# A change to a kernel

A Trainium2 kernel in raw Bass. Each change is traced through the code before it is run; then its result is given, and at the end why.

## The inputs

From the reference program:

~~~python
kernel_name = 'mk_perceiver_d2_seqx_r4_a83f61'
~~~

The reference program's inputs, by name, type and shape:

~~~text
x: float32 [16, 64, 256]
ctx_1024: float32 [16, 1601, 256]
mask_B_ik0: int32 [16]
mask_Bx1xSxS2_fk0: float32 [16, 1, 64, 1601]
L0_xattn_Wq: float32 [256, 256]
L0_xattn_Wk: float32 [256, 256]
L0_xattn_Wv: float32 [256, 256]
L0_xattn_Wo: float32 [256, 256]
L0_attn_time_decay: float32 [256]
L0_attn_time_first: float32 [256]
L0_attn_Wk_t: float32 [256, 256]
L0_attn_Wv_t: float32 [256, 256]
L0_attn_Wr_t: float32 [256, 256]
L0_attn_Wk_c: float32 [1024, 256]
L0_attn_Wv_c: float32 [256, 1024]
L0_attn_Wr_c: float32 [256, 256]
L0_attn_ln1_g: float32 [256]
L0_attn_ln1_b: float32 [256]
L0_attn_ln2_g: float32 [256]
L0_attn_ln2_b: float32 [256]
L0_attn_mix_k: float32 [256]
L0_attn_mix_v: float32 [256]
L0_attn_mix_r: float32 [256]
L0_attn_cmix_k: float32 [256]
L0_attn_cmix_r: float32 [256]
L0_ffn_Wr: float32 [256, 8]
L0_ffn_W1: float32 [8, 256, 1024]
L0_ffn_b1: float32 [8, 1024]
L0_ffn_W2: float32 [8, 1024, 256]
L0_ffn_b2: float32 [8, 256]
L1_xattn_Wq: float32 [256, 256]
L1_xattn_bq: float32 [256]
L1_xattn_Wk: float32 [256, 256]
L1_xattn_bk: float32 [256]
L1_xattn_Wv: float32 [256, 256]
L1_xattn_bv: float32 [256]
L1_xattn_Wo: float32 [256, 256]
L1_xattn_bo: float32 [256]
L1_attn_Wq: float32 [256, 256]
L1_attn_Wk: float32 [256, 128]
L1_attn_Wv: float32 [256, 128]
L1_attn_Wo: float32 [256, 256]
L1_attn_lambda_q1: float32 [8]
L1_attn_lambda_k1: float32 [8]
L1_attn_lambda_q2: float32 [8]
L1_attn_lambda_k2: float32 [8]
L1_attn_rms_w: float32 [16]
L1_ffn_w_router: float32 [256]
L1_ffn_w_block: float32 [256, 256]
~~~

## The kernel

This version passes the check below. Parts that the changes do not touch are left out, as marked.

~~~python
from contextlib import ExitStack
import numpy as np
import concourse.bass as bass
from concourse import mybir
F32 = mybir.dt.float32
F32R = mybir.dt.float32r
ACT = mybir.ActivationFunctionType
ALU = mybir.AluOpType
AX = mybir.AxisListType
P = 128
NB, T, D, KEYS = 16, 64, 256, 1601
TOK = NB * T
NT = TOK // P
HALVES = D // P
BANK = 512
# ... lines 16 to 24 left out
    parts = []
    def put(name, a):
        a = np.asarray(a, np.float32)
        full = np.zeros((P, a.shape[1]), np.float32)
        full[:a.shape[0]] = a
        CONST[name] = (sum(x.shape[1] for x in parts), a.shape[1])
        parts.append(full)
# ... lines 32 to 51 left out
    return np.concatenate(parts, axis=1)
CONSTANTS = shape_constants()
class Chip:
    def __init__(self, nc):
        self.nc, self.used = nc, []
    def sem(self, name):
        self.used.append(self.nc.alloc_semaphore(name))
        return self.used[-1]
# ... lines 60 to 62 left out
        self.used = []
def after(eng, sem, count):
    if not isinstance(count, int) or count > 0:
        eng.wait_ge(sem, count)
def counted(eng, sem):
    at = [0]
    def link(ins):
        at[0] += 1
        ins.then_inc(sem, 1)
        eng.wait_ge(sem, at[0])
    return link
def split_products(nc, out, stat, mov, start, stop):
    (sh, sl), (mh, ml) = stat, mov
    nc.tensor.matmul(out, sh, mh, start=start, stop=False)
    nc.tensor.matmul(out, sh, ml, start=False, stop=False)
    return nc.tensor.matmul(out, sl, mh, start=False, stop=stop)
# ... lines 79 to 81 left out
        block = ctx.enter_context(nc.Block())
        @block.sync
        def _(sp):
            sp.dma_start(chip.x[:, :, :], dram["x"].rearrange("n p c -> p n c")).then_inc(loaded, 16)
            sp.dma_start(chip.const[:, :], dram["constants"]).then_inc(loaded, 16)
            sp.wait_ge(loaded, 32)
def norm_stage(nc, chip, x, y, yT, weights, affine=None, twice=False, more_sync=None, more_pool=None, tag=""):
    with ExitStack() as ctx:
        def sb(name, shape, dt=F32):
            return ctx.enter_context(nc.sbuf_tensor(name + tag, shape, dt))
        def sem(name):
            return chip.sem(name + tag)
# ... lines 94 to 97 left out
        chain, var_ready, std_ready, y_ready = (
            sem("norm_" + n) for n in ("chain", "var_ready", "std_ready", "y_ready"))
        turned, loaded = sem("norm_turned"), sem("norm_loaded")
        block = ctx.enter_context(nc.Block())
        rounds = [(x, y), (y, z)] if twice else [(x, y)]
        @block.sync
        def _(sp):
            for tile, view in weights:
                sp.dma_start(tile, view).then_inc(loaded, 16)
            if more_sync is not None:
                more_sync(sp)
            if weights:
                sp.wait_ge(loaded, 16 * len(weights))
        if more_pool is not None:
            @block.gpsimd
            def _(pool):
                more_pool(pool, loaded)
# ... lines 115 to 158 left out
def chan(w):
    return w.rearrange("(c p) n -> p c n", p=P)
# ... lines 161 to 164 left out
        block = ctx.enter_context(nc.Block())
        @block.sync
        def _(sp):
            cross.load(sp, 0, 2)
            cross.load(sp, 0, 3)
# ... lines 170 to 178 left out
        def _(dve):
            for h in range(HALVES):
                for q in range(2):
                    dve.wait_ge(done, 2 * h + q + 1)
                    nc.vector.tensor_scalar(qT[:, h, BANK * q:BANK * q + BANK], ps[2 * h + q][:, :],
                                            bq[:, h:h + 1], scale, ALU.add, ALU.mult)
        @block.scalar
        def _(act):
            for s in cross.stack:
                for j in range(4):
                    nc.scalar.activation(s[96:P, j, :], chip.cst("one")[96:P, :].to_broadcast([PW, KPAD]), ACT.Copy)
        @block.gpsimd
        def _(pool):
            cross.split(pool, 0, 2)
            cross.split(pool, 0, 3)
class Cross:
    def __init__(self, nc, chip, ctx, ctxT, tag):
        def sb(name, shape, dt=F32):
            return ctx.enter_context(nc.sbuf_tensor(name + tag, shape, dt))
        self.nc, self.ctxT = nc, ctxT
# ... lines 199 to 213 left out
        w, cols = self.width(j), slice(BANK * j, BANK * j + self.width(j))
# ... lines 215 to 250 left out
    RING = 3
# ... lines 252 to 256 left out
        def sb(name, shape, dt=F32):
            return ctx.enter_context(nc.sbuf_tensor(name + tag, shape, dt))
        def sem(name):
            return chip.sem(name + tag)
# ... lines 261 to 266 left out
        parts = sb("max_parts", [P, 4, 4])
# ... lines 268 to 285 left out
        block = ctx.enter_context(nc.Block())
        def even(chunk):
            return cross.width(chunk) + (cross.width(chunk) & 1)
        def rows(tile):
            return min(P, KEYS - P * tile)
# ... lines 291 to 631 left out
        ones = ctx.enter_context(nc.sbuf_tensor("ones" + tag, [1, P], F32))
        block = ctx.enter_context(nc.Block())
# ... lines 634 to 655 left out
def rwkv_stage(nc, chip, dram, tag):
    F = 4 * D
    FC = F // P
    with ExitStack() as ctx:
        def sb(name, shape, dt=F32):
            return ctx.enter_context(nc.sbuf_tensor(name + tag, shape, dt))
        y, shifted = sb("y", [P, NT, D]), sb("shifted", [P, HALVES, NB, T + 1])
        cols = {n: sb(n, [P, HALVES]) for n in ("ln1_g", "ln1_b", "ln2_g", "ln2_b", "time_first")}
# ... lines 664 to 668 left out
            def _(dve):
                nc.vector.memset(shifted[:, :, :, 0:1], 0.0)
# ... lines 671 to 677 left out
        norm_stage(nc, chip, chip.x, y, target, weights, affine=(cols["ln1_g"], cols["ln1_b"]), twice=True, tag=tag)
# ... lines 679 to 684 left out
        now, before = shifted[:, h, :, 1:T + 1], shifted[:, h, :, 0:T]
# ... lines 686 to 688 left out
def time_mix(nc, chip, y, shifted, mixes, first, wt, tag):
    EPS = 1e-8
    with ExitStack() as ctx:
        def sb(name, shape, dt=F32):
            return ctx.enter_context(nc.sbuf_tensor(name + tag, shape, dt))
        def sem(name):
            return chip.sem(name + tag)
        rest = sb("rest", [P, 5, HALVES])
        mixed, part = [sb(f"mixed{i}", [P, HALVES, TOK]) for i in range(3)], sb("part", [P, NB, T])
# ... lines 698 to 703 left out
        chain, mixed_ready, projected, kept = sem("chain"), sem("mixed_ready"), sem("projected"), sem("kept")
# ... lines 705 to 708 left out
        block = ctx.enter_context(nc.Block())
# ... lines 710 to 712 left out
        def _(dve):
# ... lines 714 to 764 left out
            for q in range(NT // 2):
                dve.wait_ge(wkv_turned, q + 1)
                rows = y[:, 2 * q:2 * q + 2, :]
                nc.vector.tensor_tensor(rows, rows, ps[q][:, :].rearrange("p (a c) -> p a c", c=D), ALU.add)
        @block.tensor
        def _(pe):
            for i, n in enumerate(("Wk_t", "Wv_t", "Wr_t")):
                pe.wait_ge(mixed_ready, i + 1)
                for h in range(HALVES):
                    for q in range(2):
                        bank = 4 * (i % 2) + 2 * h + q
# ... lines 776 to 790 left out
        def _(act):
            for i in range(3):
                for h in range(HALVES):
                    for q in range(2):
                        act.wait_ge(projected, 4 * i + 2 * h + q + 1)
                        nc.scalar.activation(kvr[i][:, h, BANK * q:BANK * q + BANK],
                                             ps[4 * (i % 2) + 2 * h + q][:, :],
                                             ACT.Sigmoid if i == 2 else ACT.Copy).then_inc(kept, 1)
            for h in range(HALVES):
                for t, before, f, after in ((e, e_in, ACT.Exp, e_out), (gap, gap_in, ACT.Exp, gap_out),
# ... lines 801 to 804 left out
                    nc.scalar.activation(t[:, :], t[:, :], f).then_inc(after, 1)
def channel_mix(nc, chip, y, shifted, mixes, wrc, wkc, wvc, tag):
    FC = wvc.shape[1]
    with ExitStack() as ctx:
        def sb(name, shape, dt=F32):
            return ctx.enter_context(nc.sbuf_tensor(name + tag, shape, dt))
        def sem(name):
            return chip.sem(name + tag)
        rest, part = sb("crest", [P, 5, HALVES]), sb("cpart", [P, NB, T])
        mixed = [sb(f"cmixed{i}", [P, HALVES, TOK]) for i in range(2)]
        hidden, gate = sb("hidden", [P, FC, TOK]), sb("gate", [P, NT, D])
        pk = [ctx.enter_context(nc.psum_tensor(f"ck{i}{tag}", [P, BANK], F32)) for i in range(4)]
        pv = [ctx.enter_context(nc.psum_tensor(f"cv{i}{tag}", [P, BANK], F32)) for i in range(4)]
        chain, mixed_ready, up, relu, squared = (sem("cchain"), sem("cmixed_ready"), sem("up"), sem("relu"),
                                                 sem("squared"))
        gated, gate_ready, down = sem("gated"), sem("gate_ready"), sem("down")
        block = ctx.enter_context(nc.Block())
        @block.vector
        def _(dve):
# ... lines 824 to 830 left out
            for n in range(NT):
                dve.wait_ge(gate_ready, n // 2 + 1)
                dve.wait_ge(down, 2 * (n // 2) + 2)
# ... lines 834 to 837 left out
        def _(pe):
            pe.wait_ge(mixed_ready, 1)
            for q in range(2):
                for f in range(FC):
# ... lines 842 to 847 left out
                    ins.then_inc(up, 1)
# ... lines 849 to 855 left out
            for n in range(NT):
                if n % 4 == 0:
                    pe.wait_ge(squared, FC * (n // 4 + 1))
                pe.wait_ge(gate_ready, n // 2 + 1)
                for f in range(FC):
                    ins = nc.tensor.matmul(pv[n // 2][:, D * (n % 2):D * (n % 2) + D], hidden[:, f, P * n:P * n + P],
                                           wvc[:, f, :], start=f == 0, stop=f == FC - 1)
                ins.then_inc(down, 1)
        @block.scalar
        def _(act):
            for u in range(2 * FC):
                act.wait_ge(up, u + 1)
                q, f = u // FC, u % FC
                nc.scalar.activation(hidden[:, f, BANK * q:BANK * q + BANK], pk[u % 4][:, :], ACT.Relu).then_inc(relu, 1)
            for i in range(4):
                act.wait_ge(gated, i + 1)
                nc.scalar.activation(gate[:, 2 * i:2 * i + 2, :], pv[i][:, :].rearrange("p (a c) -> p a c", c=D),
                                     ACT.Sigmoid).then_inc(gate_ready, 1)
        @block.gpsimd
        def _(pool):
            for u in range(2 * FC):
# ... lines 877 to 1093 stand in the diff
    with ExitStack() as ctx:
        def sb(name, shape, dt=F32):
            return ctx.enter_context(nc.sbuf_tensor(name + tag, shape, dt))
        def sem(name):
            return chip.sem(name + tag)
        yT, wo = sb("yT", [P, HALVES, TOK]), sb("wo", [P, HALVES, D])
        wq, wk, wv = sb("wq", [P, HALVES, 2 * D]), sb("wk", [P, HALVES, D]), sb("wv", [P, HALVES, P])
        lam, gain = sb("lam", [P, 4, HD]), sb("gain", [P, 2 * HD])
        with nc.sbuf_tensor("y" + tag, [P, NT, D], F32) as y:
            def all_rows(a):
                return a.rearrange("(o d) -> o d", o=1).to_broadcast([P, a.shape[0]])
            weights = [(wq[:, :, :], chan(dram["dWq"])), (wk[:, :, :], chan(dram["dWk"])),
                       (wv[:, :, :], chan(dram["L1_attn_Wv"])), (wo[:, :, :], chan(dram["dWo"])),
                       (gain[:, :], all_rows(dram["L1_attn_rms_w"]))]
            weights += [(lam[:, i, :], all_rows(dram["L1_attn_lambda_" + n])) for i, n in
                        enumerate(("q1", "k1", "q2", "k2"))]
# ... lines 1110 to 1113 left out
        with ExitStack() as c2:
            twice = c2.enter_context(nc.sbuf_tensor("twice" + tag, [P, HALVES, NB, 2, T], F32))
# ... lines 1116 to 1119 left out
            chain, projected, rotated, v_done, lam_in, lam_out, doubled = [
# ... lines 1121 to 1124 left out
            def _(pool):
                for c in range(HALVES):
                    src = yT[:, c, :].rearrange("p (b t) -> p b t", t=T)
                    for a in range(2):
                        nc.gpsimd.tensor_copy(twice[:, c, :, a, :], src).then_inc(doubled, 1)
            @block.tensor
            def _(pe):
                for i in range(3):
                    for q in range(2):
                        for sw in range(2):
                            bank = (4 * i + 2 * q + sw) % 8
# ... lines 1136 to 1153 left out
            def _(dve):
# ... lines 1155 to 1157 left out
                nc.vector.tensor_reduce(ls[:, 0:2], lp[:, :, :], AX.X, ALU.add).then_inc(lam_in, 1)
                for i in range(3):
                    for q in range(2):
                        bank = (4 * i + 2 * q) % 8
# ... lines 1162 to 1179 left out
            def _(act):
                act.wait_ge(lam_in, 1)
                nc.scalar.activation(ls[:, 0:2], ls[:, 0:2], ACT.Exp).then_inc(lam_out, 1)
# ... lines 1183 to 1188 left out
        with ExitStack() as c3:
            sq = c3.enter_context(nc.sbuf_tensor("sq" + tag, [P, NB, P], F32))
            ms = c3.enter_context(nc.sbuf_tensor("ms" + tag, [P, ALL], F32))
            pt = [c3.enter_context(nc.psum_tensor(f"ht{i}{tag}", [P, BANK], F32)) for i in range(4)]
            chain, squared, mean_ready, root, normed, turned = [
# ... lines 1194 to 1208 left out
            def _(dve):
# ... lines 1210 to 1219 left out
                nc.vector.tensor_tensor(groups(heads), groups(heads), gain[:, :].rearrange(
                    "p (o d) -> p o d", o=1).to_broadcast([P, ALL, 2 * HD]), ALU.mult).then_inc(normed, 1)
            @block.tensor
            def _(pe):
                pe.wait_ge(normed, 1)
                for b in range(NB):
                    ins = nc.tensor.transpose(pt[b // 4][:, P * (b % 4):P * (b % 4) + P], heads[:, b, :], chip.ident)
                    if b % 4 == 3:
                        ins.then_inc(turned, 1)
        output_stage(nc, chip, qT, wo, None, None, 0, tag)
def causal_maps(nc, chip, qT, kT, v, heads, unit_weight, tag):
    U, KV, HD = 16, 8, 8
    with ExitStack() as ctx:
        def sb(name, shape, dt=F32):
            return ctx.enter_context(nc.sbuf_tensor(name + tag, shape, dt))
        def sem(name):
            return chip.sem(name + tag)
# ... lines 1237 to 1243 left out
        pt = [ctx.enter_context(nc.psum_tensor(f"dt{i}{tag}", [P, BANK], F32)) for i in range(2)]
        po = [ctx.enter_context(nc.psum_tensor(f"do{i}{tag}", [P, BANK], F32)) for i in range(2)]
        blocks_ready, scored, shifted, exp_done, waits_passed = (sem("blocks_ready"), sem("scored"), sem("shifted"),
# ... lines 1247 to 1249 left out
        block = ctx.enter_context(nc.Block())
        def wide(a):
            return a.rearrange("p (u o) -> p u o", o=1).to_broadcast([P, U, T])
        def bodies(eng, body):
            body(0, 0)
            body(1, 1)
            with eng.Fori(1, NB // 2) as i:
                body(2 * i, 0)
                body(2 * i + 1, 1)
# ... lines 1259 to 1262 left out
            def passed(sem_, count):
                pool.wait_ge(sem_, count)
                pool.sem_inc(waits_passed, 1)
# ... lines 1266 to 1303 left out
            def body(b, par):
                scores(b, par)
                if known(b, 1):
                    values(b - 1, 1 - par)
# ... lines 1308 to 1315 left out
            def body(b, par):
                act.wait_ge(shifted, b + 1)
                nc.scalar.activation(sc[par][:, :, :], sc[par][:, :, :], ACT.Exp).then_inc(exp_done, 1)
                if known(b, 1):
                    move(b - 1, 1 - par)
# ... lines 1321 to 1348 left out
            def body(b, par):
                take(b, par)
                if known(b, 2):
                    keep(b - 2, par)
                if known(b, 1):
                    weigh(b - 1, 1 - par)
# ... lines 1355 to 1358 left out
def depths_stage(nc, chip, dram, tag):
    KEPT = float(int(T * 0.75))
    with ExitStack() as ctx:
        def sb(name, shape, dt=F32):
            return ctx.enter_context(nc.sbuf_tensor(name + tag, shape, dt))
        def sem(name):
            return chip.sem(name + tag)
        y, yT, w, wr = sb("y", [P, NT, D]), sb("yT", [P, HALVES, TOK]), sb("w", [P, HALVES, D]), sb("wr", [P, D])
# ... lines 1367 to 1374 left out
        chain, own_ready, spread, projected, gelus = [sem(n) for n in ("fchain", "own_ready", "spread", "fprojected",
                                                                       "gelus")]
        block = ctx.enter_context(nc.Block())
        def wide(t, n):
            return t[:, :].rearrange("p (n o) -> p n o", o=1).to_broadcast([P, NT, n])
        def table(name):
            return chip.cst(name).rearrange("p (o t) -> p o t", o=1).to_broadcast([P, NT, T])
# ... lines 1382 to 1393 left out
        def _(act):
            for i in range(4):
                act.wait_ge(projected, i + 1)
                nc.scalar.activation(out[:, 2 * i:2 * i + 2, :], pm[i][:, :].rearrange("p (a c) -> p a c", c=D),
                                     ACT.Gelu_apprx_tanh).then_inc(gelus, 1)
        @block.vector
        def _(dve):
# ... lines 1401 to 1404 left out
            nc.vector.tensor_tensor(own[:, :, :], table("own_column"), wide(score, T), ALU.mult).then_inc(own_ready, 1)
# ... lines 1406 to 1423 left out
def cross_stage(nc, chip, dram, layer, tag, mask):
    with ExitStack() as ctx:
        def sb(name, shape, dt=F32):
            return ctx.enter_context(nc.sbuf_tensor(name + tag, shape, dt))
# ... lines 1428 to 1430 left out
        w_step = chip.sem("w_step" + tag)
# ... lines 1432 to 1434 left out
        with ExitStack() as ctx2:
            split = [[ctx2.enter_context(nc.sbuf_tensor(n + tag, [P, HALVES, D], F32R))
                      for n in (w + "_hi", w + "_lo")] for w in ("wk", "wv")]
            with ExitStack() as ctx3:
                y, yT, wq, wk, wv = [ctx3.enter_context(nc.sbuf_tensor(n + tag, [P, *s], F32)) for n, s in
# ... lines 1440 to 1449 left out
                def early_splits(pool, loaded):
# ... lines 1451 to 1456 left out
                    for i, (w, (hi, lo)) in enumerate(zip((wk, wv), split)):
                        nc.gpsimd.tensor_copy(hi[:, :, :], w[:, :, :]).then_inc(w_step, 1)
                        pool.wait_ge(w_step, i + 1)
# ... lines 1460 to 1462 left out
                norm_stage(nc, chip, chip.x, y, lambda h, q: yT[:, h, BANK * q:BANK * q + BANK], weights,
                           more_sync=early_loads, more_pool=early_splits, tag=tag)
# ... lines 1465 to 1470 left out
        block = ctx.enter_context(nc.Block())
        @block.sync
        def _(sp):
            sp.dma_start(out.rearrange("n p c -> p n c"), chip.x[:, :, :]).then_inc(stored, 16)
            sp.wait_ge(stored, 16)
STAGES = "ABCDEF"
def build(nc, dram, out):
    with ExitStack() as ctx:
        chip = Chip(nc)
        chip.x = ctx.enter_context(nc.sbuf_tensor("x", [P, NT, D], F32))
        chip.const = ctx.enter_context(nc.sbuf_tensor("const", list(CONSTANTS.shape), F32))
        chip.cst = lambda name: chip.const[:, CONST[name][0]:CONST[name][0] + CONST[name][1]]
        chip.ident = chip.cst("ident")
# ... lines 1484 to 1488 left out
            rwkv_stage(nc, chip, dram, "_b")
            chip.end_stage()
        if "C" in STAGES:
            experts_stage(nc, chip, dram, "_c")
            chip.end_stage()
        if "D" in STAGES:
            cross_stage(nc, chip, dram, "L1_xattn_", "_d", dram["mask"])
            chip.end_stage()
        if "E" in STAGES:
            differential_stage(nc, chip, dram, "_e")
            chip.end_stage()
        if "F" in STAGES:
            depths_stage(nc, chip, dram, "_f")
        store(nc, chip, out)
COLUMNS = ["L0_attn_" + n for n in ("ln1_g", "ln1_b", "ln2_g", "ln2_b", "time_first", "mix_k", "mix_v", "mix_r",
# ... lines 1504 to 1510 stand in the diff
            o[k] = v
    for k in ("Wk_t", "Wv_t", "Wr_t", "Wk_c", "Wv_c", "Wr_c"):
        o["L0_attn_" + k] = a["L0_attn_" + k].T
    for k in ("Wq", "Wk", "Wv", "Wo"):
        o["L1_xattn_" + k] = a["L1_xattn_" + k].T
    for n in COLUMNS:
        o[n] = a[n].reshape(HALVES, P).T
    o["L0_ffn_b1"] = a["L0_ffn_b1"].reshape(8, 8, P).transpose(0, 2, 1)
    wq = a["L1_attn_Wq"].reshape(D, 8, 2, 2, 8).transpose(0, 2, 1, 3, 4)
    wk = a["L1_attn_Wk"].reshape(D, 8, 2, 8)
    swap = [4, 5, 6, 7, 0, 1, 2, 3]
    o["dWq"] = np.concatenate([wq.reshape(D, D), wq[..., swap].reshape(D, D)], axis=1)
    o["dWk"] = np.concatenate([wk.reshape(D, P), wk[..., swap].reshape(D, P)], axis=1)
    o["dWo"] = a["L1_attn_Wo"].reshape(8, 2, 16, D).transpose(1, 0, 2, 3).reshape(D, D)
    return {k: np.ascontiguousarray(v) for k, v in o.items()}
def kernel(**inputs):
# ... lines 1527 to 1530 left out
    dram = {k: nc.dram_tensor("in_" + k, v.shape, mybir.dt.from_np(v.dtype), kind="ExternalInput").ap()
# ... lines 1532 to 1535 left out
~~~

## The check

Each version is built for the chip and then run in the instruction-level simulator with its race detector on. The run must end, and the outputs must be finite and agree with the reference within bounds. A version can fail by a data race, a semaphore race, a deadlock, NaN or inf, wrong values, a read of memory that it has not written, or a refusal by the build. The simulator fills memory that was never written with NaN and refuses most reads of bytes that still belong to an earlier tile.

## Change 1, to the kernel above

~~~diff
--- before.py
+++ after.py
@@ -877,217 +877,309 @@
                 pool.wait_ge(relu, u + 1)
                 t = hidden[:, u % FC, BANK * (u // FC):BANK * (u // FC) + BANK]
                 nc.gpsimd.tensor_tensor(t, t, t, ALU.mult).then_inc(squared, 1)
+SLOTS, E, F = 15, 8, 1024
+FC = F // P
+TABLE = {}
+def dispatch_tables():
+    r = np.arange(P)
+    parts = []
+    def put(name, a):
+        a = np.asarray(a, np.float32) * np.ones((P, 1), np.float32)
+        TABLE[name] = (sum(x.shape[1] for x in parts), a.shape[1])
+        parts.append(a)
+    put("below", r[:, None] < r[None, :])
+    put("ones", np.ones((1, P)))
+    put("steps", [[128.0 * k for k in range(E)]])
+    put("lower", [[float(k < e) for e in range(E) for k in range(E)]])
+    put("slot", [[float(s) for s in range(SLOTS)]])
+    put("expert", [[float(e) for e in range(E)]])
+    put("place", [[float(c) for c in range(BANK)]])
+    put("chunk", [[float(BANK * k) for k in range(4)]])
+    put("own_place", 128.0 * np.arange(SLOTS)[None, :] + r[:, None])
+    return np.concatenate(parts, axis=1)
+TABLES = dispatch_tables()
 def experts_stage(nc, chip, dram, tag):
-    E, F = 8, 1024
-    FC = F // P
     w1_d, w2_d, b1_d = dram["L0_ffn_W1"], dram["L0_ffn_W2"], dram["L0_ffn_b1"]
     with ExitStack() as ctx:
         def sb(name, shape, dt=F32):
             return ctx.enter_context(nc.sbuf_tensor(name + tag, shape, dt))
         def sem(name):
             return chip.sem(name + tag)
-        yh, yl = sb("y_hi", [P, HALVES, TOK], F32R), sb("y_lo", [P, HALVES, TOK], F32R)
-        gate, b2 = sb("gate", [P, NT, E]), sb("b2", [E, D])
-        w1r, w2r = sb("w1_raw", [P, HALVES, F]), sb("w2_raw", [P, FC, D])
-        b1 = [sb(f"b1_{i}", [P, FC]) for i in range(2)]
-        w1 = [[sb(f"w1_{n}{i}", [P, HALVES, F], F32R) for n in ("hi", "lo")] for i in range(2)]
-        with ExitStack() as ctx2:
-            y, yT, wr = [ctx2.enter_context(nc.sbuf_tensor(n + tag, [P, *s], F32)) for n, s in
-                         (("y", [NT, D]), ("yT", [HALVES, TOK]), ("wr", [HALVES, E]))]
-            norm_stage(nc, chip, chip.x, y, lambda h, q: yT[:, h, BANK * q:BANK * q + BANK],
-                       [(wr[:, :, :], chan(dram["L0_ffn_Wr"])), (b2[:, :], dram["L0_ffn_b2"])], tag=tag)
-            route(nc, chip, yT, yh, yl, wr, gate, b2, tag)
-        w2 = [[sb(f"w2_{n}{i}", [P, FC, D], F32R) for n in ("hi", "lo")] for i in range(2)]
-        g = [sb(f"g{i}", [P, BANK]) for i in range(2)]
-        gh = [sb(f"g_hi{i}", [P, FC, BANK], F32R) for i in range(2)]
-        gl = [sb(f"g_lo{i}", [P, FC, BANK], F32R) for i in range(2)]
-        hid = [ctx.enter_context(nc.psum_tensor(f"hid{i}{tag}", [P, BANK], F32)) for i in range(4)]
-        out = [ctx.enter_context(nc.psum_tensor(f"eo{i}{tag}", [P, BANK], F32)) for i in range(4)]
-        w1_in, w2_in, w_step, w1_ready, w2_ready, b1_in, waits_passed = (
-            sem("w1_in"), sem("w2_in"), sem("w_step"), sem("w1_ready"), sem("w2_ready"), [sem("b1_in0"), sem("b1_in1")],
-            sem("waits_passed"))
-        hid_done, gelu_done, g_hi_done, g_ready = sem("hid_done"), sem("gelu_done"), sem("g_hi_done"), sem("g_ready")
-        out_done, added = sem("out_done"), sem("added")
-        block = ctx.enter_context(nc.Block())
-        def bodies(eng, body):
-            body(0, 0)
-            with eng.Fori(0, E // 2 - 1) as i:
-                body(2 * i + 1, 1)
-                body(2 * i + 2, 0)
-            body(E - 1, 1)
-        @block.sync
-        def _(sp):
-            def body(e, par):
-                after(sp, w1_ready, e)
-                sp.dma_start(w1r[:, :, :], w1_d[bass.ds(e, 1), :, :].rearrange("a (c p) n -> p (a c) n", p=P)
-                             ).then_inc(w1_in, 16)
-                after(sp, gelu_done, 16 * (e - 1))
-                sp.dma_start(b1[par][:, :], b1_d[bass.ds(e, 1), :, :].rearrange("a p f -> p (a f)")
-                             ).then_inc(b1_in[par], 16)
-                after(sp, w2_ready, e)
-                sp.dma_start(w2r[:, :, :], w2_d[bass.ds(e, 1), :, :].rearrange("a (f p) n -> p (a f) n", p=P)
-                             ).then_inc(w2_in, 16)
-            bodies(sp, body)
-        @block.gpsimd
-        def _(pool):
-            def passed(sem_, count):
-                pool.wait_ge(sem_, count)
-                pool.sem_inc(waits_passed, 1)
-            def body(e, par):
-                passed(w1_in, 16 * e + 16)
-                if not isinstance(e, int) or e >= 2:
-                    passed(hid_done, 16 * (e - 1))
-                nc.gpsimd.tensor_copy(w1[par][0][:, :, :], w1r[:, :, :]).then_inc(w_step, 1)
-                passed(w_step, 2 * e + 1)
-                nc.gpsimd.tensor_tensor(w1[par][1][:, :, :], w1r[:, :, :], w1[par][0][:, :, :].bitcast(F32),
-                                        ALU.subtract).then_inc(w1_ready, 1)
-                passed(w2_in, 16 * e + 16)
-                if not isinstance(e, int) or e >= 2:
-                    passed(out_done, 8 * (e - 1))
-                nc.gpsimd.tensor_copy(w2[par][0][:, :, :], w2r[:, :, :]).then_inc(w_step, 1)
-                passed(w_step, 2 * e + 2)
-                nc.gpsimd.tensor_tensor(w2[par][1][:, :, :], w2r[:, :, :], w2[par][0][:, :, :].bitcast(F32),
-                                        ALU.subtract).then_inc(w2_ready, 1)
-            bodies(pool, body)
-        @block.tensor
-        def _(pe):
-            def up(e, par, part):
-                pe.wait_ge(w1_ready, e + 1)
-                for f in range(FC):
-                    u = 16 * e + FC * part + f
-                    after(pe, gelu_done, u - 3)
-                    for c in range(HALVES):
-                        cols, toks = slice(P * f, P * f + P), slice(BANK * part, BANK * part + BANK)
-                        ins = split_products(nc, hid[f % 4][:, :], (w1[par][0][:, c, cols], w1[par][1][:, c, cols]),
-                                             (yh[:, c, toks], yl[:, c, toks]), c == 0, c == 1)
-                    ins.then_inc(hid_done, 1)
-            def down(e, par, part):
-                pe.wait_ge(w2_ready, e + 1)
-                pe.wait_ge(g_ready, 16 * e + FC * part + FC)
-                for t in range(4):
-                    k = 2 * e + part
-                    pe.wait_ge(added, 4 * k + t + 1)
-                    for f in range(FC):
-                        cols = slice(P * t, P * t + P)
-                        ins = split_products(nc, out[t][:, D * part:D * part + D],
-                                             (gh[part][:, f, cols], gl[part][:, f, cols]),
-                                             (w2[par][0][:, f, :], w2[par][1][:, f, :]), f == 0, f == FC - 1)
-                    ins.then_inc(out_done, 1)
-            def body(e, par):
-                up(e, par, 0)
-                if not (isinstance(e, int) and e == 0):
-                    down(e - 1, 1 - par, 1)
-                up(e, par, 1)
-                down(e, par, 0)
-            bodies(pe, body)
-            down(E - 1, 1, 1)
-        @block.scalar
-        def _(act):
-            def body(e, par):
-                act.wait_ge(b1_in[par], 8 * (e - par) + 16)
-                for part in range(2):
-                    for f in range(FC):
-                        u = 16 * e + FC * part + f
-                        act.wait_ge(hid_done, u + 1)
-                        after(act, g_ready, u - 1)
-                        nc.scalar.activation(g[f % 2][:, :], hid[f % 4][:, :], ACT.Gelu,
-                                             bias=b1[par][:, f:f + 1]).then_inc(gelu_done, 1)
-            bodies(act, body)
-        @block.vector
-        def _(dve):
-            dve.sem_inc(added, 4)
-            def add(e, part):
-                for t in range(4):
-                    k = 2 * e + part
-                    tile = chip.x[:, 4 * part + t, :]
-                    dve.wait_ge(out_done, 4 * k + t + 1)
-                    nc.vector.scalar_tensor_tensor(tile, out[t][:, D * part:D * part + D],
-                                                   gate[:, 4 * part + t, bass.ds(e, 1)], tile, ALU.mult,
-                                                   ALU.add).then_inc(added, 1)
-            def body(e, par):
-                for part in range(2):
-                    for f in range(FC):
-                        u = 16 * e + FC * part + f
-                        dve.wait_ge(gelu_done, u + 1)
-                        nc.vector.tensor_copy(gh[part][:, f, :], g[f % 2][:, :]).then_inc(g_hi_done, 1)
-                        dve.wait_ge(g_hi_done, u + 1)
-                        nc.vector.tensor_tensor(gl[part][:, f, :], g[f % 2][:, :], gh[part][:, f, :].bitcast(F32),
-                                                ALU.subtract).then_inc(g_ready, 1)
-                    if part:
-                        add(e, 0)
-                    elif not (isinstance(e, int) and e == 0):
-                        add(e - 1, 1)
-            bodies(dve, body)
-            add(E - 1, 1)
-def route(nc, chip, yT, yh, yl, wr, gate, b2, tag):
-    E = 8
+        y, yT, wr = sb("y", [P, NT, D]), sb("yT", [P, HALVES, TOK]), sb("wr", [P, HALVES, E])
+        tables, b1, b2 = sb("tables", [P, TABLES.shape[1]]), sb("b1", [P, E, FC]), sb("b2", [E, D])
+        w2, w2_in = sb("w2", [P, E * FC, D]), sem("w2_in")
+        def load_w2(sp):
+            for e in range(E):
+                sp.dma_start(w2[:, FC * e:FC * e + FC, :],
+                             w2_d[e:e + 1, :, :].rearrange("a (f p) n -> p (a f) n", p=P)).then_inc(w2_in, 16)
+        norm_stage(nc, chip, chip.x, y, lambda h, q: yT[:, h, BANK * q:BANK * q + BANK],
+                   [(wr[:, :, :], chan(dram["L0_ffn_Wr"])), (tables[:, :], dram["dispatch_tables"]),
+                    (b2[:, :], dram["L0_ffn_b2"]), (b1[:, :, :], b1_d.rearrange("e p f -> p e f"))],
+                   more_sync=load_w2, tag=tag)
+        dispatched_experts(nc, chip, y, yT, wr, tables, b1, b2, w1_d, w2, w2_in, tag)
+def dispatched_experts(nc, chip, y, yT, wr, tables, b1, b2, w1_d, w2, w2_in, tag):
+    CHUNKS, RING = 4, 3
     with ExitStack() as ctx:
         def sb(name, shape, dt=F32):
             return ctx.enter_context(nc.sbuf_tensor(name + tag, shape, dt))
         def sem(name):
             return chip.sem(name + tag)
-        logits, key, col = sb("logits", [P, NT, E]), sb("key", [P, NT, E]), [sb(f"col{i}", [P, NT]) for i in range(3)]
-        gT = sb("gT", [E, NT, P])
-        pl = ctx.enter_context(nc.psum_tensor("pl" + tag, [P, BANK], F32))
-        pt = [ctx.enter_context(nc.psum_tensor(f"pt{i}{tag}", [P, BANK], F32)) for i in range(2)]
-        pb = [ctx.enter_context(nc.psum_tensor(f"pb{i}{tag}", [P, BANK], F32)) for i in range(4)]
-        chain, logits_done, shifted_l, exps, gate_ready, gate_turned, gate_kept, bias_done, hi_done = [
-            sem(n) for n in ("rchain", "logits_done", "shifted_l", "exps", "gate_ready", "gate_turned", "gate_kept",
-                             "bias_done", "hi_done")]
+        yh, yl = sb("y_hi", [P, NT, D], F32R), sb("y_lo", [P, NT, D], F32R)
+        lg, key, tmp = sb("logits", [P, NT, E]), sb("key", [P, NT, E]), sb("tmp", [P, NT, E])
+        top, best, total, pmax, pos = [sb(n, [P, NT]) for n in ("top", "best", "total", "pmax", "pos")]
+        used, first, before_chunk = sb("used", [P, E]), sb("first", [P, E]), sb("pos_in_chunk", [P, CHUNKS, NT])
+        upto, which, which_int = sb("upto", [P, SLOTS, E]), sb("which", [P, SLOTS]), sb("which_int", [P, SLOTS], mybir.dt.int32)
+        b1_wide, b1_slot = sb("b1_wide", [P, SLOTS, FC * E]), sb("b1_slot", [P, SLOTS, FC])
+        keyT, diag, posT = sb("keyT", [E, NT, P]), sb("diag", [P, NT, P]), sb("posT", [P, TOK])
+        perm = [sb(f"perm{i}", [P, NT // 2, BANK], F32R) for i in range(2)]
+        permT = [sb(f"permT{i}", [P, TOK], F32R) for i in range(2)]
+        ysT = sb("sortedT", [P, HALVES, SLOTS * P])
+        w1 = [sb(f"w1_{i}", [P, HALVES, F]) for i in range(RING)]
+        g = [sb(f"g{i}", [P, FC, P]) for i in range(2)]
+        o = [[sb(f"o_{n}{i}", [P, D], F32R) for n in ("hi", "lo")] for i in range(2)]
+        misc = ctx.enter_context(nc.psum_tensor("misc" + tag, [P, BANK], F32))
+        hid = [ctx.enter_context(nc.psum_tensor(f"hid{i}{tag}", [P, BANK], F32)) for i in range(2)]
+        out = ctx.enter_context(nc.psum_tensor("eo" + tag, [P, 2, D], F32))
+        comb = [ctx.enter_context(nc.psum_tensor(f"comb{i}{tag}", [P, BANK], F32)) for i in range(4)]
+        chain, hi_done, y_split = sem("chain"), sem("hi_done"), sem("y_split")
+        logits_done, shifted, exps, key_ready, counted_all = (
+            sem(n) for n in ("logits_done", "shifted", "exps", "key_ready", "counted_all"))
+        slots_ready, b1_ready, perm_ready, perm_used = (
+            sem(n) for n in ("slots_ready", "b1_ready", "perm_ready", "perm_used"))
+        key_turned, key_kept, diag_ready, pos_spread, pos_kept = (
+            sem(n) for n in ("key_turned", "key_kept", "diag_ready", "pos_spread", "pos_kept"))
+        sorted_done, sorted_kept = sem("sorted_done"), sem("sorted_kept")
+        w1_in = [sem(f"w1_in{i}") for i in range(RING)]
+        up_done, gelu_done, down_done, o_hi_done, o_ready = (
+            sem(n) for n in ("up_done", "gelu_done", "down_done", "o_hi_done", "o_ready"))
+        permT_ready, combined, added = sem("permT_ready"), sem("combined"), sem("added")
         block = ctx.enter_context(nc.Block())
-        def wide(t):
-            return t[:, :].rearrange("p (n o) -> p n o", o=1).to_broadcast([P, NT, E])
+        def table(name):
+            return tables[:, TABLE[name][0]:TABLE[name][0] + TABLE[name][1]]
+        def wide(t, n):
+            return t.rearrange("p (n o) -> p n o", o=1).to_broadcast([P, t.shape[1], n])
+        def rows(t, n):
+            return t.rearrange("p (o c) -> p o c", o=1).to_broadcast([P, n, t.shape[1]])
+        def places(k):
+            return min(BANK, SLOTS * P - BANK * k)
+        logits_bank, counts = misc[:, 0:NT * E], misc[:, NT * E:NT * E + (NT + 1) * E]
+        counts3 = counts.rearrange("p (n e) -> p n e", e=E)
+        @block.sync
+        def _(sp):
+            sp.wait_ge(slots_ready, 1)
+            for s in range(SLOTS):
+                e = sp.value_load(which_int[0:1, s:s + 1], min_val=0, max_val=E - 1)
+                after(sp, up_done, 8 * (s - RING) + 8)
+                sp.dma_start(w1[s % RING][:, :, :], w1_d[bass.ds(e, 1), :, :].rearrange("a (c p) n -> p (a c) n", p=P)
+                             ).then_inc(w1_in[s % RING], 16)
         @block.gpsimd
         def _(pool):
-            nc.gpsimd.tensor_copy(yh[:, :, :], yT[:, :, :]).then_inc(hi_done, 1)
+            nc.gpsimd.tensor_copy(yh[:, :, :], y[:, :, :]).then_inc(hi_done, 1)
             pool.wait_ge(hi_done, 1)
-            nc.gpsimd.tensor_tensor(yl[:, :, :], yT[:, :, :], yh[:, :, :].bitcast(F32), ALU.subtract)
+            nc.gpsimd.tensor_tensor(yl[:, :, :], y[:, :, :], yh[:, :, :].bitcast(F32), ALU.subtract).then_inc(y_split, 1)
         @block.tensor
         def _(pe):
+            def dispatch(k):
+                w = places(k)
+                for piece in range(2):
+                    pe.wait_ge(perm_ready, 2 * k + piece + 1)
+                    if k >= 2 and piece == 0:
+                        pe.wait_ge(sorted_kept, 2 * (k - 2) + 2)
+                    for c in range(HALVES):
+                        for i in range(NT // 2):
+                            n, bank = NT // 2 * piece + i, comb[2 * (k % 2) + c]
+                            nc.tensor.matmul(bank[:, 0:w], yh[:, n, P * c:P * c + P], perm[piece][:, i, 0:w],
+                                             start=n == 0, stop=False)
+                            ins = nc.tensor.matmul(bank[:, 0:w], yl[:, n, P * c:P * c + P], perm[piece][:, i, 0:w],
+                                                   start=False, stop=n == NT - 1)
+                        if piece == 1:
+                            ins.then_inc(sorted_done, 1)
+                        elif c == 1:
+                            ins.then_inc(perm_used, 1)
+            def up(s):
+                pe.wait_ge(w1_in[s % RING], 16 * (s // RING) + 16)
+                if s % 4 == 0:
+                    pe.wait_ge(sorted_kept, 2 * (s // 4) + 2)
+                for f in range(FC):
+                    after(pe, gelu_done, FC * (s - 1) + f + 1)
+                    for c in range(HALVES):
+                        ins = nc.tensor.matmul(hid[f // 4][:, P * (f % 4):P * (f % 4) + P],
+                                               w1[s % RING][:, c, P * f:P * f + P], ysT[:, c, P * s:P * s + P],
+                                               start=c == 0, stop=c == 1)
+                    ins.then_inc(up_done, 1)
+            def down(s, e):
+                pe.wait_ge(gelu_done, FC * s + FC)
+                after(pe, o_ready, s - 1)
+                for f in range(FC):
+                    ins = nc.tensor.matmul(out[:, s % 2, :], g[s % 2][:, f, :],
+                                           w2[:, bass.ds(e * FC + f, 1), :].rearrange("p a n -> p (a n)"),
+                                           start=f == 0, stop=f == FC - 1)
+                ins.then_inc(down_done, 1)
+            def combine(s):
+                pe.wait_ge(permT_ready, s + 1)
+                pe.wait_ge(o_ready, s + 1)
+                for n in range(NT):
+                    bank = comb[n // 2][:, D * (n % 2):D * (n % 2) + D]
+                    nc.tensor.matmul(bank, permT[s % 2][:, P * n:P * n + P], o[s % 2][0][:, :], start=False, stop=False,
+                                     skip_group_check=True)
+                    ins = nc.tensor.matmul(bank, permT[s % 2][:, P * n:P * n + P], o[s % 2][1][:, :], start=False,
+                                           stop=s == SLOTS - 1, skip_group_check=True)
+                    if s == SLOTS - 1 or n == NT - 1:
+                        ins.then_inc(combined, 1)
             for n in range(NT):
                 for c in range(HALVES):
-                    ins = nc.tensor.matmul(pl[:, E * n:E * n + E], yT[:, c, P * n:P * n + P], wr[:, c, :],
+                    ins = nc.tensor.matmul(logits_bank[:, E * n:E * n + E], yT[:, c, P * n:P * n + P], wr[:, c, :],
                                            start=c == 0, stop=c == 1)
             ins.then_inc(logits_done, 1)
-            pe.wait_ge(gate_ready, 1)
+            pe.wait_ge(key_ready, 1)
+            nc.tensor.matmul(counts[:, 0:NT * E], table("below"), key[:, :, :].rearrange("p n e -> p (n e)"),
+                             start=True, stop=False, skip_group_check=True)
             for n in range(NT):
-                ins = nc.tensor.transpose(pt[n // 4][0:E, P * (n % 4):P * (n % 4) + P], gate[:, n, :], chip.ident)
-            ins.then_inc(gate_turned, 1)
-            pe.wait_ge(gate_kept, 2)
+                left = NT - n
+                ins = nc.tensor.matmul(counts3[:, n + 1:NT + 1, :], table("ones"),
+                                       key[:, n:n + 1, :].to_broadcast([P, left, E]), start=False, stop=n == NT - 1,
+                                       skip_group_check=True)
+            ins.then_inc(counted_all, 1)
             for n in range(NT):
-                ins = nc.tensor.matmul(pb[n // 2][:, D * (n % 2):D * (n % 2) + D], gT[:, n, :], b2[:, :],
-                                       start=True, stop=True)
-            ins.then_inc(bias_done, 1)
+                ins = nc.tensor.transpose(hid[n // 4][0:E, P * (n % 4):P * (n % 4) + P], key[:, n, :], chip.ident)
+            ins.then_inc(key_turned, 1)
+            pe.wait_ge(slots_ready, 1)
+            expert = [pe.value_load(which_int[0:1, s:s + 1], min_val=0, max_val=E - 1) for s in range(SLOTS)]
+            pe.wait_ge(y_split, 1)
+            dispatch(0)
+            dispatch(1)
+            pe.wait_ge(diag_ready, 1)
+            pe.wait_ge(key_kept, 2)
+            for i in range(2):
+                ins = nc.tensor.matmul(hid[i][:, :], table("ones"),
+                                       diag[:, 4 * i:4 * i + 4, :].rearrange("p n c -> p (n c)"), start=True, stop=True)
+            ins.then_inc(pos_spread, 1)
+            dispatch(2)
+            dispatch(3)
+            pe.wait_ge(pos_kept, 2)
+            up(0)
+            pe.wait_ge(sorted_kept, 2 * CHUNKS)
+            for n in range(NT):
+                nc.tensor.matmul(comb[n // 2][:, D * (n % 2):D * (n % 2) + D], keyT[:, n, :], b2[:, :],
+                                 start=n % 2 == 0, stop=False, skip_group_check=True)
+            pe.wait_ge(w2_in, 16 * E)
+            for s in range(SLOTS):
+                if s + 1 < SLOTS:
+                    up(s + 1)
+                if s:
+                    combine(s - 1)
+                down(s, expert[s])
+            combine(SLOTS - 1)
         @block.scalar
         def _(act):
-            act.wait_ge(shifted_l, 1)
-            nc.scalar.activation(logits[:, :, :], logits[:, :, :], ACT.Exp).then_inc(exps, 1)
+            def keep_sorted(k):
+                for c in range(HALVES):
+                    act.wait_ge(sorted_done, 2 * k + c + 1)
+                    nc.scalar.activation(ysT[:, c, BANK * k:BANK * k + places(k)], comb[2 * (k % 2) + c][:, 0:places(k)],
+                                         ACT.Copy).then_inc(sorted_kept, 1)
+            def gelu(s):
+                for f in range(FC):
+                    act.wait_ge(up_done, FC * s + f + 1)
+                    if f == 0:
+                        after(act, down_done, s - 1)
+                    nc.scalar.activation(g[s % 2][:, f, :], hid[f // 4][:, P * (f % 4):P * (f % 4) + P], ACT.Gelu,
+                                         bias=b1_slot[:, s, f:f + 1]).then_inc(gelu_done, 1)
+            def keep_hi(s):
+                act.wait_ge(down_done, s + 1)
+                after(act, combined, s - 1)
+                nc.scalar.activation(o[s % 2][0][:, :], out[:, s % 2, :], ACT.Copy).then_inc(o_hi_done, 1)
+            act.wait_ge(shifted, 1)
+            nc.scalar.activation(lg[:, :, :], lg[:, :, :], ACT.Exp).then_inc(exps, 1)
+            act.wait_ge(key_turned, 1)
+            for i in range(2):
+                nc.scalar.activation(keyT[:, 4 * i:4 * i + 4, :], hid[i][0:E, :].rearrange("p (n c) -> p n c", c=P),
+                                     ACT.Copy).then_inc(key_kept, 1)
+            keep_sorted(0)
+            keep_sorted(1)
+            act.wait_ge(pos_spread, 1)
+            for i in range(2):
+                nc.scalar.activation(posT[:, BANK * i:BANK * i + BANK], hid[i][:, :], ACT.Copy).then_inc(pos_kept, 1)
+            keep_sorted(2)
+            keep_sorted(3)
+            act.wait_ge(b1_ready, 1)
+            for s in range(SLOTS):
+                gelu(s)
+                if s:
+                    keep_hi(s - 1)
+            keep_hi(SLOTS - 1)
         @block.vector
         def _(dve):
             link = counted(dve, chain)
+            def permutation(k):
+                w = places(k)
+                for piece in range(2):
+                    if k:
+                        dve.wait_ge(perm_used, k) if piece == 0 else dve.wait_ge(sorted_done, 2 * k)
+                    half = before_chunk[:, k, NT // 2 * piece:NT // 2 * piece + NT // 2]
+                    nc.vector.tensor_tensor(perm[piece][:, :, 0:w], rows(table("place")[:, 0:w], NT // 2), wide(half, w),
+                                            ALU.is_equal).then_inc(perm_ready, 1)
+            def back(s):
+                after(dve, combined, s - 1)
+                nc.vector.tensor_scalar(permT[s % 2][:, :], posT[:, :], table("own_place")[:, s:s + 1], None,
+                                        ALU.is_equal).then_inc(permT_ready, 1)
+            def keep_lo(s):
+                dve.wait_ge(o_hi_done, s + 1)
+                nc.vector.tensor_tensor(o[s % 2][1][:, :], out[:, s % 2, :], o[s % 2][0][:, :].bitcast(F32),
+                                        ALU.subtract).then_inc(o_ready, 1)
             dve.wait_ge(logits_done, 1)
-            link(nc.vector.tensor_copy(logits[:, :, :], pl[:, 0:NT * E].rearrange("p (n e) -> p n e", e=E)))
-            link(nc.vector.tensor_reduce(col[0][:, :], logits[:, :, :], AX.X, ALU.max))
-            nc.vector.tensor_tensor(logits[:, :, :], logits[:, :, :], wide(col[0]), ALU.subtract).then_inc(shifted_l, 1)
+            link(nc.vector.tensor_copy(lg[:, :, :], logits_bank.rearrange("p (n e) -> p n e", e=E)))
+            link(nc.vector.tensor_reduce(top[:, :], lg[:, :, :], AX.X, ALU.max))
+            nc.vector.tensor_tensor(lg[:, :, :], lg[:, :, :], wide(top[:, :], E), ALU.subtract).then_inc(shifted, 1)
             dve.wait_ge(exps, 1)
-            link(nc.vector.tensor_reduce(col[0][:, :], logits[:, :, :], AX.X, ALU.max))
-            link(nc.vector.tensor_reduce(col[1][:, :], logits[:, :, :], AX.X, ALU.add))
-            link(nc.vector.reciprocal(col[1][:, :], col[1][:, :]))
-            link(nc.vector.tensor_tensor(col[1][:, :], col[0][:, :], col[1][:, :], ALU.mult))
-            link(nc.vector.tensor_tensor(key[:, :, :], logits[:, :, :], wide(col[0]), ALU.is_equal))
+            link(nc.vector.tensor_reduce(top[:, :], lg[:, :, :], AX.X, ALU.max))
+            link(nc.vector.tensor_tensor(key[:, :, :], lg[:, :, :], wide(top[:, :], E), ALU.is_equal))
             link(nc.vector.tensor_tensor(key[:, :, :], key[:, :, :], chip.cst("expert_order").rearrange(
                 "p (o e) -> p o e", o=1).to_broadcast([P, NT, E]), ALU.mult))
-            link(nc.vector.tensor_reduce(col[2][:, :], key[:, :, :], AX.X, ALU.max))
-            link(nc.vector.tensor_tensor(key[:, :, :], key[:, :, :], wide(col[2]), ALU.is_equal))
-            nc.vector.tensor_tensor(gate[:, :, :], key[:, :, :], wide(col[1]), ALU.mult).then_inc(gate_ready, 1)
-            dve.wait_ge(gate_turned, 1)
-            for i in range(2):
-                nc.vector.tensor_copy(gT[:, 4 * i:4 * i + 4, :], pt[i][0:E, :].rearrange("p (a c) -> p a c", c=P)
-                                      ).then_inc(gate_kept, 1)
-            dve.wait_ge(bias_done, 1)
-            for i in range(4):
-                rows = chip.x[:, 2 * i:2 * i + 2, :]
-                nc.vector.tensor_tensor(rows, rows, pb[i][:, :].rearrange("p (a c) -> p a c", c=D), ALU.add)
+            link(nc.vector.tensor_reduce(best[:, :], key[:, :, :], AX.X, ALU.max))
+            nc.vector.tensor_tensor(key[:, :, :], key[:, :, :], wide(best[:, :], E), ALU.is_equal).then_inc(key_ready, 1)
+            link(nc.vector.tensor_reduce(total[:, :], lg[:, :, :], AX.X, ALU.add))
+            link(nc.vector.reciprocal(total[:, :], total[:, :]))
+            nc.vector.tensor_tensor(pmax[:, :], top[:, :], total[:, :], ALU.mult)
+            dve.wait_ge(counted_all, 1)
+            link(nc.vector.tensor_tensor(tmp[:, :, :], wide(counts3[:, NT, :], E), rows(table("steps"), E), ALU.is_gt))
+            link(nc.vector.tensor_reduce(used[:, :], tmp[:, :, :], AX.X, ALU.add))
+            link(nc.vector.tensor_tensor(tmp[:, :, :], rows(used[:, :], E),
+                                         table("lower").rearrange("p (e k) -> p e k", k=E), ALU.mult))
+            link(nc.vector.tensor_reduce(first[:, :], tmp[:, :, :], AX.X, ALU.add))
+            link(nc.vector.scalar_tensor_tensor(tmp[:, :, :], rows(first[:, :], NT), 128.0, counts3[:, 0:NT, :],
+                                                ALU.mult, ALU.add))
+            link(nc.vector.tensor_tensor(tmp[:, :, :], tmp[:, :, :], key[:, :, :], ALU.mult))
+            link(nc.vector.tensor_reduce(pos[:, :], tmp[:, :, :], AX.X, ALU.add))
+            link(nc.vector.tensor_tensor(upto[:, :, :], rows(first[:, :], SLOTS), wide(table("slot"), E), ALU.is_le))
+            link(nc.vector.tensor_reduce(which[:, :], upto[:, :, :], AX.X, ALU.add))
+            link(nc.vector.tensor_scalar(which[:, :], which[:, :], -1.0, None, ALU.add))
+            nc.vector.tensor_copy(which_int[:, :], which[:, :]).then_inc(slots_ready, 1)
+            link(nc.vector.tensor_tensor(before_chunk[:, :, :], rows(pos[:, :], CHUNKS), wide(table("chunk"), NT),
+                                         ALU.subtract))
+            permutation(0)
+            permutation(1)
+            nc.vector.tensor_tensor(diag[:, :, :], rows(chip.ident, NT), wide(pos[:, :], P), ALU.mult).then_inc(diag_ready, 1)
+            permutation(2)
+            permutation(3)
+            link(nc.vector.tensor_tensor(upto[:, :, :], rows(table("expert"), SLOTS), wide(which[:, :], E), ALU.is_equal))
+            for s in range(SLOTS):
+                ins = nc.vector.tensor_tensor(b1_wide[:, s, :].rearrange("p (f e) -> p f e", e=E),
+                                              upto[:, s:s + 1, :].to_broadcast([P, FC, E]),
+                                              b1[:, :, :].rearrange("p e f -> p f e"), ALU.mult)
+            link(ins)
+            nc.vector.tensor_reduce(b1_slot[:, :, :].rearrange("p s f -> p (s f)"),
+                                    b1_wide[:, :, :].rearrange("p s (f e) -> p (s f) e", e=E), AX.X,
+                                    ALU.add).then_inc(b1_ready, 1)
+            dve.wait_ge(pos_kept, 2)
+            back(0)
+            for s in range(SLOTS):
+                if s + 1 < SLOTS:
+                    back(s + 1)
+                keep_lo(s)
+            for n in range(NT):
+                dve.wait_ge(combined, SLOTS + n)
+                nc.vector.scalar_tensor_tensor(chip.x[:, n, :], comb[n // 2][:, D * (n % 2):D * (n % 2) + D],
+                                               pmax[:, n:n + 1], chip.x[:, n, :], ALU.mult, ALU.add)
 def differential_stage(nc, chip, dram, tag):
     U, S, KV, HD = 16, T, 8, 8
     LAMBDA_INIT = 0.8 - 0.6 * float(np.exp(-0.3 * 12))
@@ -1504,7 +1596,7 @@
                                      "cmix_k", "cmix_r")] + ["L1_xattn_" + n for n in ("bq", "bk", "bv")]
 def laid_out(inputs):
     a = {k: np.asarray(v) for k, v in inputs.items()}
-    o = {"x": a["x"].reshape(NT, P, D), "constants": CONSTANTS, "ctxT": a["ctx_1024"].transpose(0, 2, 1),
+    o = {"x": a["x"].reshape(NT, P, D), "constants": CONSTANTS, "dispatch_tables": TABLES, "ctxT": a["ctx_1024"].transpose(0, 2, 1),
          "mask": a["mask_Bx1xSxS2_fk0"].reshape(NB, T, KEYS)}
     for k, v in a.items():
         if k.startswith(("L0_", "L1_")):
~~~

### Trace

1. Hunks in order.
 - Hunk 1 adds the globals `SLOTS, E, F`, `FC` and `TABLES` (882 columns). It rewrites `experts_stage`, removes `route`, and adds `dispatched_experts`. PSUM there: `misc`, `hid[0..1]`, `out`, `comb[0..3]`. New semaphores include `up_done`, `combined` and `o_ready`. Registers come from `value_load`.
 - Hunk 2 adds `"dispatch_tables": TABLES` to the laid-out inputs.

2. Names and bytes. `dram["dispatch_tables"]` gets its array in hunk 2 and is loaded into `tables` in the norm stage. Columns: 128+128+8+64+15+8+512+4+15 = 882, or 3528 bytes.

3. SBUF per partition.
 - Outer: x 8192, y 8192, yT 8192, wr 64, tables 3528, b1 256, b2 1024, w2 65536, total 94984.
 - Inner: yh and yl 16384; lg, key, tmp 768; five columns 160; used and first 64; before_chunk 128; upto 480; which pair 120; b1_wide 3840; b1_slot 480; keyT, diag, posT 12288; perm 16384; permT 8192; ysT 15360; w1 24576; g 8192; o 4096, total 111512.
 - The sum is 206496 plus `const`. Against about 208 KiB, `const` may have about 1,580 columns. Its lines are left out; the names printed (ident 128, one 1, expert_order 8, own_column 64) are small. The total is tight and not provable.

4. PSUM space: misc 1, hid 2, `out` [2, 256] fp32 = 2048 bytes 1, comb 4, which is 8 banks exactly.

5. Routing arithmetic. `counts` first gets `below` with `start=True`, then `counts3[:, n+1:NT+1, :]` with `start=False`. Column block 8 has its bits cleared by that start, so its first write overwrites and later ones add. Block 8 ends as the total per expert. `used` = the number of 128k below the count, `first` = its prefix sum, `which` = the largest e with first <= s. An empty expert in the middle shares `first` with its successor, and the larger index is taken, which is right. At most 8+7 = 15 slots are needed, and `SLOTS` is 15. Slots past the end give 7, inside `max_val`.

6. Unfilled places: do they hold NaN? A column of `perm` with no match is all zeros, so `ysT` gets 0 there, and the matching `permT` row is zero. Values stay finite.

7. Dispatch chain for deadlock. `permutation(1)` waits `perm_used` 1 and `sorted_done` 2, both from `dispatch(0)`, which needs only `perm_ready` 1 and 2. `diag` follows on DVE, and PE meets `diag_ready` after `dispatch(1)`. ACT order is keyT, sorted 0, 1, posT, 2, 3, matching PE's order. `dispatch(2)` waits `sorted_kept` 2, so the pair comb[0], comb[1] has been read. For c=0 ACT reads one bank while PE fills the other. No cycle and no shared bank here.

8. Main loop trips. s=0: up(1), down(0). s=1: up(2), combine(0), down(1). combine(0) waits `o_ready` 1, from keep_lo(0), which follows keep_hi(0), which follows down(0). ACT runs gelu(1) before keep_hi(0), and gelu(1) needs only up(1). s=14: combine(13), down(14), then combine(14). back(s+1) waits `combined` s, from combine(s-1), already fed. No cycle. The w1 ring: slot 3 waits `up_done` 8, the end of up(0), and its semaphore count is 32.

9. Does `out`, one bank for both parities, collide? down(s) sits behind combine(s-1) on PE, which waited `o_ready >= s`. Both reads of the previous half, ACT then DVE, are finished by then. The bank is serial although its halves alternate.

10. Does `hid` get the same protection? In `up(0)`, `after(pe, gelu_done, FC * (s - 1) + f + 1)` gives -7 at f=0 and 0 at f=7, so no wait is emitted for any f. After f=0, `ins.then_inc(up_done, 1)` brings `up_done` to 1. ACT then runs gelu(0), f=0, reading `hid[0][:, 0:128]`. At the same time PE writes f=1 into `hid[0][:, 128:256]`. No semaphore orders the two.
 The Trainium skill's PSUM page says two engines on one bank and quadrant at once collide even at disjoint columns, and asks for a guard by bank. `hid[f // 4]` puts four f in one bank, and both accesses span 128 partitions.

11. Can timing keep them apart? ACT's wait on `b1_ready` might delay gelu(0) past up(0). Then take up(1): f=0 waits `gelu_done` 1 only. ACT goes on with gelu(0) f=1, reading `hid[0][:, 128:256]`, while PE writes `hid[0][:, 0:128]` with `start=True`. The wait covers the same columns, not the bank. A middle trip, up(8), repeats it: f=2 waits 59, while ACT reads f=3 of slot 7 from the same bank. So the pair recurs in nearly every slot.

12. The same question at the end. `dve.wait_ge(combined, SLOTS + n)`: combine(0..13) give 14, and combine(14) gives 15 at n=0. DVE reads `comb[0][:, 0:256]` while PE writes n=1 into `comb[0][:, 256:512]`. This is a second unordered sharing of a bank, PE write against DVE read.

13. The removed code shows the contrast. It used `hid[f % 4]` as whole banks with `after(pe, gelu_done, u - 3)`, and `down` waited `added` before touching the other half of `out[t]`. `channel_mix` still waits `down, 2 * (n // 2) + 2`, both halves of a bank, before its read. The new stage lost that bank spacing.

14. Remaining places. `pmax` has no link, but later linked DVE instructions stand between it and the final read. `b1_wide`: the link is on the last of 15 instructions on a FIFO queue. `g` is rewritten after `down_done` s-1. `o` is rewritten after `combined` s-1, and DVE inherits this through `o_hi_done`. `keyT` is covered by `key_kept` 2. `w2` is waited at its full 128. `comb` bias: n odd uses `start=False` on bits cleared by n even, so it overwrites. F32R operands pair with F32R, and widths 512 and 384 are even. The fifteen PE registers held at once cannot be judged from the printed lines.

15. Weighing. Data flow, counts and values close. What stays open is PE writing `hid` while ACT reads another quarter of the same bank, recurring in the slots, and the same with `comb` at the end. The forecast is a PSUM bank conflict, a form of data race, met first at up/gelu of the first slots. Lesser doubts are the SBUF total with the unseen `const`, and a detector that might compare only bytes, in which case the version would pass.

Verdict before the run: it fails with a data race (chance of passing: 35 in 100).

### Result

The version failed with a data race.

~~~text
PsumBankConflict: PSUM bank conflict (core 0): Activation READ(hid0_c) and the earlier PE WRITE(hid0_c) both use PSUM bank 1, partitions 0-31, and nothing orders them: the earlier instruction is PE instruction #8027 and engine Activation is only synchronized with PE instructions through #8021.
Prior Instruction I-17181 :  PE Matmult out=[dt.float32@hid0_c_set+384:[[512, 128], [1, 128]]] in=[dt.float32@sortedT_c_set+1920:[[3840, 128], [1, 128]], dt.float32@w1_0_c_set+1408:[[2048, 128], [1, 128]]] start_tensor_calc=False stop_tensor_calc=True tile_size=(128, 128) tile_position=(0, 0)  update:S[up_done_c]++1
Current Instruction I-18959 : ACT Activation wait:S[up_done_c]>=1 out=[dt.float32@g0_c_set:[[1024, 128], [1, 128]]] in=[dt.float32@hid0_c_set:[[512, 128], [1, 128]], dt.float32@b1_slot_c_set:[[120, 128], [1, 1]], 1, 0] func=ActivationFunctionType.Gelu  update:S[gelu_done_c]++1
~~~

## Trying a fix

Step 10 found it: Activation's first Gelu, released by `up_done_c` at 1, reads `hid0_c`; PE #8027 writes offset 384 there, beyond the synchronized #8021. Alternating both banks and waiting for the Gelu two units back separates them everywhere. Step 12's `comb` read needs both halves finished.

~~~diff
--- before.py
+++ after.py
@@ -1002,7 +1002,7 @@
                     pe.wait_ge(sorted_kept, 2 * (s // 4) + 2)
                 for f in range(FC):
-                    after(pe, gelu_done, FC * (s - 1) + f + 1)
+                    after(pe, gelu_done, FC * s + f - 1)
                     for c in range(HALVES):
-                        ins = nc.tensor.matmul(hid[f // 4][:, P * (f % 4):P * (f % 4) + P],
+                        ins = nc.tensor.matmul(hid[f % 2][:, P * (f // 2):P * (f // 2) + P],
                                                w1[s % RING][:, c, P * f:P * f + P], ysT[:, c, P * s:P * s + P],
                                                start=c == 0, stop=c == 1)
@@ -1083,5 +1083,5 @@
                     if f == 0:
                         after(act, down_done, s - 1)
-                    nc.scalar.activation(g[s % 2][:, f, :], hid[f // 4][:, P * (f % 4):P * (f % 4) + P], ACT.Gelu,
+                    nc.scalar.activation(g[s % 2][:, f, :], hid[f % 2][:, P * (f // 2):P * (f // 2) + P], ACT.Gelu,
                                          bias=b1_slot[:, s, f:f + 1]).then_inc(gelu_done, 1)
             def keep_hi(s):
@@ -1178,5 +1178,5 @@
                 keep_lo(s)
             for n in range(NT):
-                dve.wait_ge(combined, SLOTS + n)
+                dve.wait_ge(combined, SLOTS + 2 * (n // 2) + 1)
                 nc.vector.scalar_tensor_tensor(chip.x[:, n, :], comb[n // 2][:, D * (n % 2):D * (n % 2) + D],
                                                pmax[:, n:n + 1], chip.x[:, n, :], ALU.mult, ALU.add)
~~~

Unit u = 8s + f now waits for u - 1 Gelus, so its bank's previous reader has finished. The new risk is a cycle: `up(s + 1)` waits for `gelu(s + 1)`, which follows `keep_hi(s - 1)`; that needs only `down(s - 1)` and `combine(s - 3)`, both earlier on PE. The last DVE wait is 22, equal to 14 + 8. Space is unchanged. Values in the unreached slots remain a modest doubt. Chance of passing: 86 in 100.

The patched version passed the check.

The run confirms that the patched version builds and passes; it was not run on a chip. The patch cures the fault: each `hid` bank passes between PE and ACT in order. PE may now be two units ahead of ACT instead of eight, so most of `gelu(s + 1)` can no longer overlap `down(s)`. The `comb` wait also mends the final reads, but no run tested that hunk alone. No further place shows the slip.

## Why change 1 failed

The rule is the Trainium skill's PSUM page: TensorE writing and ScalarE reading one bank and quadrant together raise `PSUM_COLLISION`, even at disjoint columns, and readers mostly get wrong data. A chip would be harmed whenever the accesses overlap (not run). Before the change, one bank per unit under `hid[f % 4]` made the unit's own `hid_done` and `gelu_done` waits cover its whole bank.

The trace in hindsight. The forecast was right. Step 10 decided it: slot 0, `hid[0]`, no PE wait for any f, and ACT released by the first `up_done`. It names f=1 as the writer; the message names f=3, a later write of the same unordered run.

Steps 10 and 12 hold where they find a bank shared without order. Step 15's doubt whether the detector "might compare only bytes" is settled by disjoint columns being reported. Simulation was reached, so the build accepted the space left open in step 3, which rested on the unseen `const`, and the registers left open in step 14.

Step 12's second fault, `comb` read at `SLOTS + n`, was not reached by the failing run. The patched version no longer has it: `SLOTS + 2 * (n // 2) + 1` gives 16 for n=0 and 1, and 22 for n=6 and 7.

To carry over. When a change packs several matmul outputs into one PSUM bank, check that each engine's accesses to that bank are ordered against those of every other engine in the same quadrants, whichever columns they touch.
